# A change to a kernel

A Trainium2 kernel in raw Bass. Each change is traced through the code before it is run; then its result is given, and at the end why.

## The inputs

From the reference program:

~~~python
kernel_name = 'mk_hybrid_d2_jaxref_r8_d1c876'
~~~

The reference program's inputs, by name, type and shape:

~~~text
L0_attn_a_hidden_states: float32 [4, 512, 256]
L0_attn_a_W_in_x: float32 [512, 256]
L0_attn_a_W_in_z: float32 [512, 256]
L0_attn_a_conv_w: float32 [512, 1, 4]
L0_attn_a_conv_b: float32 [512]
L0_attn_a_W_param: float32 [1152, 512]
L0_attn_a_W_dt: float32 [32, 128]
L0_attn_a_b_dt: float32 [32]
L0_attn_a_A_log: float32 [32, 16]
L0_attn_a_D: float32 [512]
L0_attn_a_W_out: float32 [256, 512]
L0_attn_b_ln_q_g: float32 [256]
L0_attn_b_ln_q_b: float32 [256]
L0_attn_b_Wq: float32 [256, 256]
L0_attn_b_bq: float32 [256]
L0_attn_b_ln_kv_g: float32 [256]
L0_attn_b_ln_kv_b: float32 [256]
L0_attn_b_Wkv: float32 [256, 512]
L0_attn_b_bkv: float32 [512]
L0_attn_b_ln_h_g: float32 [16]
L0_attn_b_ln_h_b: float32 [16]
L0_attn_b_Wo: float32 [256, 256]
L0_attn_b_bo: float32 [256]
L0_ffn_router_w: float32 [256, 8]
L0_ffn_w_gate: float32 [8, 256, 128]
L0_ffn_w_up: float32 [8, 256, 128]
L0_ffn_w_down: float32 [8, 128, 256]
L0_ffn_sw_gate: float32 [256, 256]
L0_ffn_sw_up: float32 [256, 256]
L0_ffn_sw_down: float32 [256, 256]
L1_attn_a_q_a_w: float32 [192, 256]
L1_attn_a_q_a_ln_w: float32 [192]
L1_attn_a_q_b_w: float32 [3072, 192]
L1_attn_a_kv_a_w: float32 [1088, 256]
L1_attn_a_kv_a_ln_w: float32 [64]
L1_attn_a_kv_b_w: float32 [4096, 64]
L1_attn_a_o_w: float32 [256, 2048]
L1_attn_a_sp_q_w: float32 [256, 256]
L1_attn_a_sp_k_w: float32 [256, 256]
L1_attn_a_sp_v_w: float32 [256, 256]
L1_attn_a_sp_o_w: float32 [256, 256]
L1_attn_a_gate_w: float32 [2, 256]
L1_attn_a_gate_b: float32 [2]
L1_attn_b_Wq: float32 [256, 256]
L1_attn_b_Wk: float32 [64, 256]
L1_attn_b_Wv: float32 [64, 256]
L1_attn_b_memory: float32 [64, 64]
L1_attn_b_memory_norm: float32 [64, 1]
L1_attn_b_memory_weight: float32 [1]
L1_ffn_gate_w: float32 [16, 256]
L1_ffn_expert_gate_up: float32 [16, 352, 256]
L1_ffn_expert_down: float32 [16, 256, 176]
L1_ffn_shared_gate_up: float32 [1408, 256]
L1_ffn_shared_down: float32 [256, 704]
L1_ffn_shared_gate_vec: float32 [1, 256]
~~~

## The kernel

This version passes the check below. Parts that the changes do not touch are left out, as marked.

~~~python
from contextlib import ExitStack
import numpy as np
import concourse.bass as bass
from concourse import mybir
F32 = mybir.dt.float32
F32R = mybir.dt.float32r
U32 = mybir.dt.uint32
ALU = mybir.AluOpType
ACT = mybir.ActivationFunctionType
AX = mybir.AxisListType
P = 128
D = 256
KD = D // P
NB, L = 4, 512
T = NB * L
QT = L // P
# ... lines 17 to 28 left out
AQ = ANOPE + AROPE
# ... lines 30 to 35 left out
        self.sem, self.table, self.name = sem, table, name
        self.n, self.begin, self.loop = START, START, None
    def enter(self, loop):
        self.loop, self.begin = loop, self.n
# ... lines 40 to 44 left out
    def step(self, what=None):
        self.n += 1
        if what is not None:
            self.table[(self.name, what)] = (self.n, self.loop)
        return 1
# ... lines 50 to 53 left out
    def at(self, what, b=0):
        n, loop = self.table.get((self.name, what), (START + 1, None))
        return n if loop is None else b * self.per(loop) + n
    def begun(self, loop, b):
        return b * self.per(loop) + self.table.get((self.name, "begin", loop), START)
    def last(self, b=0):
        return self.n if self.loop is None else b * self.per(self.loop) + self.n
class Layout:
    def __init__(self, *columns):
        self.at, self.n = {}, 0
# ... lines 64 to 69 left out
    def whole(self, name):
        off, k, n = self.at[name]
        return slice(off, off + k * n)
    def put(self, packed, name, array):
        off, k, n = self.at[name]
        array = np.asarray(array)
        assert array.shape[1] == n and array.shape[0] <= k * P, (name, array.shape)
        for j in range(k):
            rows = array[j * P:(j + 1) * P]
            packed[:rows.shape[0], off + j * n:off + (j + 1) * n] = rows
# ... lines 80 to 98 left out
def build(nc, io, out, plan, table):
    ctx = ExitStack()
    with ctx:
# ... lines 102 to 116 left out
        PE = Count(sem("tensor_done"), table, "PE")
        V = Count(sem("vector_done"), table, "V")
        A = Count(sem("scalar_done"), table, "A")
        G = Count(sem("gpsimd_done"), table, "G")
# ... lines 121 to 141 left out
                    sp.wait_ge(G.sem, G.at(("cut", p - NRAW)))
                sp.dma_start(raw[:, p % NRAW, :n], src).then_inc(raw_in[p % NRAW], 16)
        def cut_pieces(pool, dests, first):
            for i, (nh, hi, nl, lo, before) in enumerate(dests):
# ... lines 146 to 149 left out
                nc.gpsimd.tensor_copy(hi, raw[:, p % NRAW, :nh]).then_inc(G.sem, G.step())
# ... lines 151 to 153 left out
                                            ALU.subtract).then_inc(G.sem, G.step(("cut", p)))
                else:
                    nc.gpsimd.memset(spare[:, :], 0.0).then_inc(G.sem, G.step(("cut", p)))
# ... lines 157 to 160 left out
        def inverse(dve, b, dst, src, turned, agree=32, add=None):
# ... lines 162 to 166 left out
            if add is not None:
                nc.vector.tensor_scalar(to, of, add, None, ALU.add).then_inc(V.sem, V.step())
                dve.wait_ge(V.sem, V.last(b))
                of = to
            nc.vector.reciprocal(to, of).then_inc(V.sem, V.step())
# ... lines 172 to 193 left out
        def ln_vec(dve, space, s, b, tag="", load=True):
# ... lines 195 to 204 left out
            inverse(dve, b, dev, dev, sq[:, 0, :]).then_inc(V.sem, V.step())
# ... lines 206 to 212 left out
            def alloc(name, shape, dt=F32):
                return space.enter_context(nc.sbuf_tensor(f"{name}_{tag}", shape, dt))
            return space, alloc
        def weights(tag, lay, alloc, lo=True):
            hi = alloc(tag + "_hi", [P, lay.n], F32R)
# ... lines 218 to 231 left out
        def mamba():
# ... lines 233 to 241 left out
            XH, XL = alloc("xn_hi", [P, KD, L], F32R), alloc("xn_lo", [P, KD, L], F32R)
# ... lines 243 to 270 left out
                def step(m, b):
                    pe.wait_ge(V.sem, V.at((s, "step lo"), b))
                    if m >= 2:
                        pe.wait_ge(V.sem, V.at((s, "du", m - 2), b))
                        pe.wait_ge(A.sem, A.at((s, "a bar", m - 2), b))
                    nc.tensor.matmul(bank[4 + m % 2], EX[:, m * P:(m + 1) * P], SHI[:, :], start=True, stop=False)
                    nc.tensor.matmul(bank[4 + m % 2], EX[:, m * P:(m + 1) * P], SLO[:, :],
                                     start=False, stop=True).then_inc(PE.sem, PE.step((s, "step", m)))
                pe.wait_ge(G.sem, G.at(("cut", first[s] + npieces - 1)))
# ... lines 280 to 312 left out
            def act(act, s):
                nc.scalar.activation(negA[:, :], c[:, C.whole("A_log")], ACT.Exp).then_inc(A.sem, A.step((s, "exp A")))
                A.enter(s)
                with act.Fori(0, NB) as b:
# ... lines 317 to 329 left out
                    nc.scalar.activation(sp_[:, 0, :], bank[3][0:MH, :], ACT.Abs,
                                         bias=c[0:MH, C.whole("b_dt")]).then_inc(A.sem, A.step())
                    act.wait_ge(A.sem, A.last(b))
                    nc.scalar.activation(sp_[:, 1, :], sp_[:, 0, :], ACT.Exp, scale=-1.0).then_inc(A.sem, A.step((s, "e")))
                    act.wait_ge(V.sem, V.at((s, "1 + e"), b))
                    nc.scalar.activation(sp_[:, 3, :], sp_[:, 2, :], ACT.Ln).then_inc(A.sem, A.step((s, "log")))
                    for m in range(MT):
                        act.wait_ge(PE.sem, PE.at((s, "step", m), b))
                        if m >= 2:
                            act.wait_ge(V.sem, V.at((s, "scan", m - 2), b))
                        nc.scalar.activation(ab[:, m % 2, :], bank[4 + m % 2], ACT.Exp,
                                             scale=negA[:, m:m + 1]).then_inc(A.sem, A.step((s, "a bar", m)))
                A.leave(NB)
            def vec(dve, s):
# ... lines 344 to 349 left out
                with dve.Fori(0, NB) as b:
                    def after_last():
                        dve.wait_ge(V.sem, V.last(b))
# ... lines 353 to 358 left out
                    for m in range(MT):
                        dve.wait_ge(A.sem, A.at((s, "x", m), b))
                        nc.vector.tensor_scalar(cv[:, m, :], pad[:, m, 0:L], c[:, C.of("conv_w", 0, m * MK, m * MK + 1)],
                                                c[:, C.of("conv_b", 0, m, m + 1)], ALU.mult, ALU.add).then_inc(V.sem, V.step())
                        for k in range(1, MK):
                            after_last()
                            nc.vector.scalar_tensor_tensor(cv[:, m, :], pad[:, m, k:k + L], c[:, C.of("conv_w", 0, m * MK + k, m * MK + k + 1)],
                                                           cv[:, m, :], ALU.mult, ALU.add).then_inc(V.sem, V.step((s, "conv", m)))
# ... lines 367 to 375 left out
                    nc.vector.tensor_scalar(sp_[:, 2, :], sp_[:, 1, :], 1.0, None, ALU.add).then_inc(V.sem, V.step((s, "1 + e")))
# ... lines 377 to 385 left out
                    nc.vector.tensor_tensor(sp_[:, 3, :], sp_[:, 3, :], sp_[:, 0, :], ALU.add).then_inc(V.sem, V.step())
# ... lines 387 to 391 left out
                    for m in range(MT):
                        dve.wait_ge(PE.sem, PE.at((s, "step", m), b))
# ... lines 394 to 400 left out
                        nc.vector.tensor_tensor_scan(hs[:, :], ab[:, m % 2, :], bu[:, :], 0.0, ALU.mult,
                                                     ALU.add).then_inc(V.sem, V.step((s, "scan", m)))
# ... lines 403 to 406 left out
                        nc.vector.scalar_tensor_tensor(y1[:, :], u[:, m, :], c[:, C.of("Dp", 0, m, m + 1)], y1[:, :],
                                                       ALU.mult, ALU.add).then_inc(V.sem, V.step())
# ... lines 409 to 416 left out
                    nc.vector.tensor_tensor(x[:, :, bass.ts(b, L)], x[:, :, bass.ts(b, L)], ps[1][:, :, :],
                                            ALU.add).then_inc(V.sem, V.step())
# ... lines 419 to 441 left out
        def front_vec(dve, s, ev, psum, xc, sq, dev, roots):
# ... lines 443 to 451 left out
            elif kind == "xn":
                dve.wait_ge(A.sem, A.at((s, ("dev", b))))
                nc.vector.reciprocal(few[:, 0, :], roots[:, 0, :]).then_inc(V.sem, V.step())
# ... lines 455 to 458 left out
        def cut(pool, s, ev, hi, lo, of, before):
            for other, count in before:
                pool.wait_ge(other.sem, count)
            nc.gpsimd.tensor_copy(hi, of).then_inc(G.sem, G.step())
            pool.wait_ge(G.sem, G.last())
            nc.gpsimd.tensor_tensor(lo, of, hi.bitcast(F32), ALU.subtract).then_inc(G.sem, G.step((s, ev)))
        def ffn(j):
# ... lines 466 to 474 left out
            XH = alloc("xn_hi", [P, KD, T], F32R)
            XL = alloc("xn_lo", [P, KD, T], F32R)
# ... lines 477 to 503 left out
            begin = [(kind, 0) for kinds in chain[:3] for kind in kinds] + [("logits", 0), ("exp", 0)]
# ... lines 505 to 540 left out
            def pool(pool, s):
# ... lines 542 to 551 left out
                for ev in events:
# ... lines 553 to 559 left out
                    elif kind == "lo":
                        pool.wait_ge(A.sem, A.at((s, ("hi", b))))
# ... lines 562 to 565 left out
            def pe(pe, s):
                for ev in events:
# ... lines 568 to 590 left out
                            pe.wait_ge(G.sem, G.at(("cut", first[s] + g * gt + t)))
# ... lines 592 to 608 left out
                    elif kind == "down":
# ... lines 610 to 612 left out
                        if t == 0 and i >= gt:
                            pe.wait_ge(V.sem, V.at((s, ("added", i - 1))))
# ... lines 615 to 618 left out
            def act(act, s):
                for ev in events:
# ... lines 621 to 623 left out
                    elif kind == "exp":
                        act.wait_ge(V.sem, V.at((s, ("logits", b))))
                        nc.scalar.activation(pr, lg[:, :, 0:E], ACT.Exp).then_inc(A.sem, A.step((s, ev)))
                        if j:
                            nc.scalar.activation(st, lg[:, :, E], ACT.Exp, scale=-1.0).then_inc(A.sem, A.step((s, ev)))
# ... lines 629 to 640 left out
            def vec(dve, s):
                def after_last():
                    dve.wait_ge(V.sem, V.last())
                nc.vector.memset(cw, 0.0).then_inc(V.sem, V.step())
                for ev in events:
# ... lines 646 to 660 left out
                    elif kind == "shares":
                        dve.wait_ge(A.sem, A.at((s, ("exp", b))))
                        nc.vector.tensor_reduce(idf[:, :, 1], pr, op=ALU.add, axis=AX.X).then_inc(V.sem, V.step())
                        after_last()
                        nc.vector.reciprocal(idf[:, :, 2], idf[:, :, 1]).then_inc(V.sem, V.step())
                        after_last()
                        nc.vector.tensor_tensor(pr, pr, idf[:, :, 2:3].to_broadcast([P, QT, E]), ALU.mult).then_inc(V.sem, V.step((s, ev)))
                    elif kind == "chosen":
# ... lines 669 to 678 left out
                        for k in range(top):
# ... lines 680 to 682 left out
                            if k:
                                after_last()
                                nc.vector.tensor_tensor(mask, mask, eq, ALU.add).then_inc(V.sem, V.step())
                    elif kind == "combine":
# ... lines 687 to 689 left out
                        nc.vector.tensor_reduce(idf[:, :, 1], mask, op=ALU.add, axis=AX.X).then_inc(V.sem, V.step())
                        after_last()
                        nc.vector.reciprocal(idf[:, :, 2], idf[:, :, 1]).then_inc(V.sem, V.step())
# ... lines 693 to 695 left out
                        if j:
                            nc.vector.tensor_scalar(idf[:, :, 3], st, 1.0, None, ALU.add).then_inc(V.sem, V.step())
                            after_last()
                            nc.vector.reciprocal(cwr[:, :, E], idf[:, :, 3]).then_inc(V.sem, V.step())
# ... lines 700 to 721 left out
                    elif kind == "added":
                        ch = seq[b][1]
                        dve.wait_ge(PE.sem, PE.at((s, ("down", b))))
                        nc.vector.tensor_tensor(x[:, :, ch * L:(ch + 1) * L], x[:, :, ch * L:(ch + 1) * L],
                                                ps[3][:, :, :], ALU.add).then_inc(V.sem, V.step((s, ev)))
# ... lines 727 to 729 left out
        class Heads:
# ... lines 731 to 748 left out
            def put(self, b, j, pos, *evs):
                g = b * self.G4 + j
                if 0 <= g < self.NG:
                    self.slots[g][pos] += evs
# ... lines 753 to 799 left out
            def psum(self, ev):
                return bank[AUXB[self.aux_no[ev] % len(AUXB)]]
# ... lines 802 to 809 left out
            def pe(self, pe, s, ev, stacked):
# ... lines 811 to 840 left out
                if kind in ("ek", "eq"):
                    g, t = ev[1:]
                    hi, lo, pattern = (self.k_tile if kind == "ek" else self.q_tile)(t if kind == "ek" and self.k_tiles else
# ... lines 844 to 871 left out
            def act(self, act, s, ev):
# ... lines 873 to 888 left out
                elif kind == "s":
                    n = self.step_no(*ev[1:])
                    act.wait_ge(PE.sem, PE.at((s, ev)))
                    nc.scalar.activation(self.PB[:, n % 8, :], self.scores(n), ACT.Exp,
                                         scale=self.scale).then_inc(A.sem, A.step((s, ("exp", n))))
# ... lines 894 to 904 left out
            def vec(self, dve, s, ev, turned):
# ... lines 906 to 912 left out
                elif kind == "bias":
# ... lines 914 to 916 left out
                    nc.vector.tensor_tensor(q, q.bitcast(F32), self.psum(ev), ALU.add).then_inc(V.sem, V.step((s, ev)))
                elif kind == "norm":
# ... lines 919 to 924 left out
                    nc.vector.reciprocal(few[:, 0, :], blocks[:, :, width]).then_inc(V.sem, V.step())
# ... lines 926 to 941 left out
        def rotary():
# ... lines 943 to 956 left out
            XH, XL = alloc("xq_hi", [P, KD, L], F32R), alloc("xq_lo", [P, KD, L], F32R)
            VH, VL = alloc("xkv_hi", [P, KD, L], F32R), alloc("xkv_lo", [P, KD, L], F32R)
            CH, CL = alloc("heads_hi", [P, 4, L], F32R), alloc("heads_lo", [P, 4, L], F32R)
            flat = raw[:, :, :].rearrange("p n w -> p (n w)")
            turned, cm, sm, t0, t1, sqh, norm = (flat[:, i * L:(i + 1) * L] for i in range(7))
# ... lines 962 to 971 left out
            def front(b):
# ... lines 973 to 998 left out
            begin = front(0) + sum(pair(0, 0, 2), []) + sum(pair(0, 1, 3), []) + [("v", 0, q) for q in range(QT)]
# ... lines 1000 to 1006 left out
            def pe(pe, s):
                heads.s = s
                pe.wait_ge(G.sem, G.at(("cut", first[s] + npieces - 1)))
                for ev in events:
# ... lines 1011 to 1037 left out
                    elif kind == "qk":
                        i = ev[2]
                        name, hi, lo = ("wq", XH, XL) if i < 2 else ("wk", VH, VL)
# ... lines 1041 to 1063 left out
            def act(act, s):
                for ev in events:
# ... lines 1066 to 1068 left out
                    elif kind == "norms":
                        act.wait_ge(V.sem, V.at((s, ("power", ev[1]))))
                        nc.scalar.activation(roots[:, 1, :], some[:, 1, :], ACT.Sqrt, scale=float(D)).then_inc(A.sem, A.step())
# ... lines 1072 to 1089 left out
                            act.wait_ge(G.sem, G.at((s, ("heads", b if i % 2 else b - 1, i - 1 if i % 2 else i + 1))))
# ... lines 1091 to 1097 left out
                    elif kind == "head affine":
                        b, i = ev[1:]
                        act.wait_ge(G.sem, G.at((s, ("head scaled", b, i))))
                        nc.scalar.activation(rc[:, i // 2, :], rc[:, i // 2, :], ACT.Identity, scale=c[:, C.whole("gh")],
                                             bias=c[:, C.whole("bh")]).then_inc(A.sem, A.step((s, ev)))
                    else:
                        heads.act(act, s, ev)
            def pool(pool, s):
                pool_loads(pool, s)
                for ev in events:
# ... lines 1108 to 1118 left out
                    elif kind == "heads":
                        i = ev[2]
                        cut(pool, s, ev, CH[:, i, :], CL[:, i, :], rc[:, i // 2, :], [(A, A.at((s, ("head affine", b, i))))])
            def vec(dve, s):
                def after_last():
                    dve.wait_ge(V.sem, V.last())
                heads.vec_begin(dve, s)
                dve.wait_ge(G.sem, G.at(("cut", first[s] + npieces - 1)))
# ... lines 1127 to 1129 left out
                for r in (0, 32):
                    nc.vector.tensor_copy(two_rows[r:r + 1, :], ones[r:r + 1, :]).then_inc(V.sem, V.step())
                    nc.vector.tensor_copy(BVR[r:r + 1, :], c[r:r + 1, C.whole("bv")]).then_inc(V.sem, V.step())
                after_last()
                nc.vector.tensor_tensor(BVR[32:33, :], c[32:33, C.whole("bv")], BVR[32:33, :].bitcast(F32),
                                        ALU.subtract).then_inc(V.sem, V.step((s, "bias rows")))
                for ev in events:
# ... lines 1137 to 1141 left out
                    elif kind == "power":
                        dve.wait_ge(A.sem, A.at((s, ("dev", b))))
                        nc.vector.reciprocal(some[:, 0, :], roots[:, 0, :]).then_inc(V.sem, V.step())
# ... lines 1145 to 1148 left out
                    elif kind == "xn":
                        dve.wait_ge(A.sem, A.at((s, ("norms", b))))
                        nc.vector.reciprocal(some[:, 2, :], roots[:, 2, :]).then_inc(V.sem, V.step())
# ... lines 1152 to 1154 left out
                        spread(dve, norm, roots[:, 1, :]).then_inc(V.sem, V.step())
# ... lines 1156 to 1158 left out
                        for m_, t_ in ((cm, "cos"), (sm, "sin")):
                            nc.vector.scalar_tensor_tensor(m_, norm, SD ** -0.25, c[:, C.whole(t_)], ALU.mult,
                                                           ALU.mult).then_inc(V.sem, V.step((s, "turning", b)))
                    elif kind == "qk":
# ... lines 1163 to 1169 left out
                        nc.vector.scalar_tensor_tensor(t0, psum(ev), bias, cm, ALU.add, ALU.mult).then_inc(V.sem, V.step())
                        nc.vector.scalar_tensor_tensor(t1, psum(ev), bias, sm, ALU.add, ALU.mult).then_inc(V.sem, V.step((s, ev)))
# ... lines 1172 to 1177 left out
                    elif kind == "head spread":
                        i = ev[2]
                        dve.wait_ge(A.sem, A.at((s, ("head dev", b, i % 2))))
                        nc.vector.reciprocal(few[:, :, :], head_roots[:, i // 2, :, :]).then_inc(V.sem, V.step())
                        spread(dve, z[:, i // 2, :], few[:, :, :].rearrange("p n c -> p (n c)"), SD).then_inc(V.sem, V.step((s, ev)))
                        after_last()
                    elif kind == "out":
                        m = ev[2]
                        dve.wait_ge(PE.sem, PE.at((s, ev)))
                        nc.vector.scalar_tensor_tensor(x[:, m, b * L:(b + 1) * L], psum(ev), c[:, C.of("bo", 0, m, m + 1)],
                                                       x[:, m, b * L:(b + 1) * L], ALU.add, ALU.add).then_inc(V.sem, V.step((s, ev)))
# ... lines 1189 to 1191 left out
        def pattern():
# ... lines 1193 to 1204 left out
            XH, XL = alloc("xn_hi", [P, KD, L], F32R), alloc("xn_lo", [P, KD, L], F32R)
            CH, CL = alloc("heads_hi", [P, 4, L], F32R), alloc("heads_lo", [P, 4, L], F32R)
            gt_ = alloc("gate", [P, 2, L])
            gated = alloc("gated", [P, KD, L])
            SEL = {"q": [lambda t: HS[:, H.of("qh", t)], lambda t: HS[:, H.of("ql", t)]],
                   "k": [lambda t: HS[:, H.of("kh", t)], lambda t: HS[:, H.of("kl", t)]],
                   "ident": HS[:, H.whole("ident")]}
            heads = Heads(alloc, SH, SD, 64, lambda h: h, SD ** -0.5,
                          lambda t: (CH[:, t // 4, :], CL[:, t // 4, :], t % 4),
                          lambda t: (CH[:, 2 + t // 4, :], CL[:, 2 + t // 4, :], t % 4), 0, c, C, SEL)
            space.close()
            OH, OL, G4 = heads.OH, heads.OL, heads.G4
            front = ("mean", "squared", "var", "dev", "xn", "xn cut")
            gate = ("gate", "gate exp", "gate spread")
            for b in range(1, NB):
                for pos, kind in zip((2, 3, 5, 6, 9, 10), front):
# ... lines 1221 to 1223 left out
                for j, pos, i in ((1, 8, 0), (2, 2, 2), (2, 8, 1), (3, 2, 3)):
                    heads.put(b - 1, j, pos, ("qk", b, i))
# ... lines 1226 to 1230 left out
            begin = [(kind, 0) for kind in front] + [("qk", 0, i) for i in (0, 2, 1, 3)] + [("v", 0, q) for q in range(QT)]
            begin += [(kind, 0) for kind in gate]
            heads.schedule(begin, [("out", NB - 1, 0), ("out", NB - 1, 1)],
                           {"mean": V, "var": V, "qk": V, "gate": V, "v": A, "out": V})
            events, psum = heads.events, heads.psum
            def stacked(ev):
                g, t = ev[1:]
                b, i = g // G4, ((g % G4) * heads.tiles + t) // 4 + (2 if ev[0] == "ek" else 0)
                return [(V, (heads.s, ("qk", b, i)))]
# ... lines 1240 to 1245 left out
            def pe(pe, s):
                heads.s = s
                pe.wait_ge(G.sem, G.at(("cut", first[s] + npieces - 1)))
                for ev in events:
# ... lines 1250 to 1259 left out
                    elif kind in ("qk", "v", "gate"):
# ... lines 1261 to 1271 left out
                    elif kind == "qk":
# ... lines 1273 to 1293 left out
            def act(act, s):
                for ev in events:
# ... lines 1296 to 1298 left out
                    elif kind == "gate exp":
                        act.wait_ge(V.sem, V.at((s, ("gate", ev[1]))))
                        nc.scalar.activation(roots[:, 1, :], columns_of(sq[:, 1, :])[:, 0, :], ACT.Exp,
                                             bias=gd[:, KD:KD + 1]).then_inc(A.sem, A.step((s, ev)))
                    elif kind == "qk":
                        act.wait_ge(PE.sem, PE.at((s, ev)))
                        nc.scalar.activation(CH[:, ev[2], :], psum(ev), ACT.Copy).then_inc(A.sem, A.step((s, "hi", ev)))
                    else:
                        heads.act(act, s, ev)
            def pool(pool, s):
                pool_loads(pool, s)
                for ev in events:
                    if ev[0] == "o cut":
                        heads.pool(pool, s, ev, KD)
                    elif ev[0] == "xn cut":
                        b = ev[1]
                        before = [(V, V.at((s, ("xn", b))))]
                        if b:
                            before.append((PE, PE.at(later(PE, (s, ("v", b - 1, QT - 1)), (s, ("gate", b - 1)), (s, ("qk", b - 1, 3))))))
                        cut(pool, s, ev, XH[:, :, :], XL[:, :, :], xc[:, :, :], before)
            def vec(dve, s):
                def after_last():
                    dve.wait_ge(V.sem, V.last())
                heads.vec_begin(dve, s)
                gw = c[:, C.whole("gatew")].rearrange("p (k g) -> p k g", k=KD)
# ... lines 1324 to 1331 left out
                for ev in events:
# ... lines 1333 to 1340 left out
                    elif kind == "gate spread":
                        dve.wait_ge(A.sem, A.at((s, ("gate exp", b))))
                        nc.vector.tensor_scalar(few[:, 1, :], roots[:, 1, :], 1.0, None, ALU.add).then_inc(V.sem, V.step())
                        after_last()
                        nc.vector.reciprocal(few[:, 0, :], few[:, 1, :]).then_inc(V.sem, V.step())
                        spread(dve, gt_[:, b % 2, :], few[:, 0, :]).then_inc(V.sem, V.step((s, ev)))
                        after_last()
                    elif kind == "qk":
                        i = ev[2]
                        dve.wait_ge(A.sem, A.at((s, "hi", ev)))
                        nc.vector.tensor_tensor(CL[:, i, :], psum(ev), CH[:, i, :].bitcast(F32), ALU.subtract).then_inc(V.sem, V.step((s, ev)))
# ... lines 1352 to 1360 left out
        def latent():
# ... lines 1362 to 1376 left out
            XH, XL = alloc("xn_hi", [P, KD, L], F32R), alloc("xn_lo", [P, KD, L], F32R)
            MH_, ML_ = alloc("qmid_hi", [P, 2, L], F32R), alloc("qmid_lo", [P, 2, L], F32R)
            KH, KL = alloc("k_hi", [P, 2, 2, L], F32R), alloc("k_lo", [P, 2, 2, L], F32R)
            QH, QL = alloc("q_hi", [P, 2, 2, L], F32R), alloc("q_lo", [P, 2, 2, L], F32R)
# ... lines 1381 to 1399 left out
            def put(g, pos, *evs):
                if 0 <= g < PAIRS:
                    slots[g][pos] += evs
            for g in range(PAIRS):
# ... lines 1404 to 1425 left out
                put(n, 12, ("norm", g))
# ... lines 1427 to 1436 left out
                if p == 0 and b + 1 < NB:
# ... lines 1438 to 1446 left out
                    put(g + 6, 5, ("power", b + 1, 0))
                    put(g + 6, 6, ("power", b + 1, 1))
                    put(g + 6, 7, ("mid dev", b + 1))
                    put(g + 6, 9, ("scale", b + 1))
# ... lines 1451 to 1453 left out
            events += [("mid", 0, m) for m in range(3)] + [("kp", 0), ("mid squared", 0), ("power", 0, 0), ("power", 0, 1),
                                                           ("mid dev", 0), ("scale", 0), ("mid cut", 0), ("tokens", 0)]
# ... lines 1456 to 1470 left out
            events += [("norm", PAIRS - 1), ("out", PAIRS // 2 - 1, 0), ("out", PAIRS // 2 - 1, 1), ("tail", NB - 1)]
            reader = {"mean": V, "var": V, "mid": A, "power": V, "tokens": A, "gate": V, "kp": A, "qp": A, "qn": V, "mx": V,
# ... lines 1473 to 1485 left out
                sp.wait_ge(G.sem, G.at(("cut", first[s] + npieces - 1)))
# ... lines 1487 to 1500 left out
            def pool(pool, s):
                stage_start(pool, s)
                cut_pieces(pool, d1, first[s])
                for ev in events:
                    kind = ev[0]
                    if kind in ("kp", "qp"):
# ... lines 1507 to 1510 left out
                        nc.gpsimd.tensor_tensor(to, rope_in, c[:, C.whole("cos")], ALU.mult).then_inc(G.sem, G.step((s, "rope read", ev)))
                        pool.wait_ge(swapped, 64 * (n + 1))
                        nc.gpsimd.tensor_tensor(swap, swap, c[:, C.whole("sin")], ALU.mult).then_inc(G.sem, G.step())
                        pool.wait_ge(G.sem, G.last())
                        nc.gpsimd.tensor_tensor(to, to, swap, ALU.add).then_inc(G.sem, G.step((s, "rope", ev)))
                    elif kind in ("xn cut", "mid cut"):
                        b = ev[1]
                        hi, lo = (XH, XL) if kind == "xn cut" else (MH_, ML_)
                        pool.wait_ge(V.sem, V.at((s, ("xn" if kind == "xn cut" else "scale", b))))
# ... lines 1520 to 1522 left out
                        nc.gpsimd.tensor_copy(hi[:, :, :], xc[:, :, :]).then_inc(G.sem, G.step())
                        pool.wait_ge(G.sem, G.last())
                        nc.gpsimd.tensor_tensor(lo[:, :, :], xc[:, :, :], hi[:, :, :].bitcast(F32),
# ... lines 1526 to 1530 left out
                    elif kind == "pattern":
                        b = ev[1]
                        pool.wait_ge(fetched, 16 * (b + 1) + START)
                        nc.gpsimd.tensor_tensor(x[:, :, b * L:(b + 1) * L], x[:, :, b * L:(b + 1) * L], pat,
                                                ALU.add).then_inc(G.sem, G.step((s, ev)))
            def pe(pe, s):
                pe.wait_ge(G.sem, G.at(("cut", first[s] + npieces - 1)))
# ... lines 1538 to 1560 left out
                for ev in events:
# ... lines 1562 to 1572 left out
                    elif kind == "power":
                        pe.wait_ge(G.sem, G.at((s, ("mid squared", ev[1]))))
                    elif kind == "tokens":
                        by_vec.append((s, ("scale", ev[1])))
# ... lines 1577 to 1597 left out
                    elif kind == "out":
                        by_vec.append((s, ("norm", 2 * ev[1] + 1)))
# ... lines 1600 to 1616 left out
                    elif kind == "power" and ev[2] == 0:
                        for k in range(2):
                            last = nc.tensor.matmul(bank[slot(ev)], ones[:, :], sq[:, k, :], start=k == 0, stop=k == 1)
                    elif kind == "power":
                        last = nc.tensor.matmul(bank[slot(ev)], ones[:, :], dev, start=True, stop=True)
                    elif kind == "tokens":
                        for q in range(QT):
                            last = nc.tensor.transpose(bank[slot(ev)][:, q * P:(q + 1) * P], lat[:, q * P:(q + 1) * P],
                                                       c[:, C.whole("ident")])
# ... lines 1626 to 1628 left out
                    elif kind in ("kp", "qp", "qn"):
                        p = ev[1] % HP
                        for k in range(2):
# ... lines 1632 to 1636 left out
                            hi, lo = (XH, XL) if kind == "kp" else (MH_, ML_)
                            last = mm3(bank[slot(ev)], wh, wl, hi[:, k, :], lo[:, k, :], k == 0, k == 1)
# ... lines 1639 to 1664 left out
            def act(act, s):
                for ev in events:
# ... lines 1667 to 1678 left out
                    elif kind == "mid dev":
                        act.wait_ge(V.sem, V.at((s, ("power", ev[1], 1))))
                        for k, size in ((0, AQR), (1, 2 * AKR)):
                            nc.scalar.activation(roots[:, 1 + k, :], sq[:, k, :].rearrange("p (c r) -> p c r", r=32)[:, :, 0], ACT.Sqrt,
                                                 bias=eps_rms[:, :], scale=1.0 / size).then_inc(A.sem, A.step((s, ev)))
# ... lines 1684 to 1688 left out
                    elif kind == "gate exp":
                        act.wait_ge(V.sem, V.at((s, ("gate", ev[1]))))
                        nc.scalar.activation(roots[:, 3, :], sq[:, 1, :].rearrange("p (c r) -> p c r", r=32)[:, :, 0], ACT.Exp,
# ... lines 1692 to 1702 left out
                    elif kind == "s" and ev[3]:
                        n = ev[1] * QT + ev[2]
                        act.wait_ge(PE.sem, PE.at((s, ev)))
                        nc.scalar.activation(PB[:, n % 2, :, :], ps[n % 2][:, :, :], ACT.Exp,
                                             scale=AQ ** -0.5).then_inc(A.sem, A.step((s, ("exp", n))))
                    elif kind == "sums":
                        g = ev[1]
                        act.wait_ge(PE.sem, PE.at((s, ("pv", g, QT - 1, 1))))
                        if g:
                            act.wait_ge(V.sem, V.at((s, ("norm", g - 1))))
# ... lines 1713 to 1716 left out
            def vec(dve, s):
                def after_last():
                    dve.wait_ge(V.sem, V.last())
                nc.vector.memset(MB[:, :, :].bitcast(F32), 0.0).then_inc(V.sem, V.step())
                nc.vector.memset(VT[:, :, :, :], 1.0).then_inc(V.sem, V.step())
                nc.vector.tensor_copy(IDR[:, :], c[:, C.whole("ident")]).then_inc(V.sem, V.step())
                nc.vector.memset(ONR[:, :, :].bitcast(F32), 0.0).then_inc(V.sem, V.step())
                gw = c[:, C.whole("gatew")].rearrange("p (k g) -> p k g", k=KD)
# ... lines 1725 to 1756 left out
                for ev in events:
# ... lines 1758 to 1767 left out
                    elif kind == "xn":
                        dve.wait_ge(A.sem, A.at((s, ("dev", ev[1]))))
                        nc.vector.reciprocal(few[:, 0, :], roots[:, 0, :]).then_inc(V.sem, V.step())
# ... lines 1771 to 1774 left out
                    elif kind == "power":
                        dve.wait_ge(PE.sem, PE.at((s, ev)))
                        nc.vector.transpose(sq[:, ev[2], :], bank[slot(ev)]).then_inc(V.sem, V.step((s, ev)))
                    elif kind == "scale":
                        dve.wait_ge(A.sem, A.at((s, ("mid dev", ev[1]))))
                        nc.vector.reciprocal(few[:, :, :], roots[:, 1:3, :]).then_inc(V.sem, V.step())
# ... lines 1781 to 1783 left out
                        nc.vector.scalar_tensor_tensor(lat, lat, c[:, C.whole("kvln")], dev, ALU.mult, ALU.mult).then_inc(V.sem, V.step())
# ... lines 1785 to 1790 left out
                    elif kind == "gate":
                        dve.wait_ge(A.sem, A.at((s, ("gate exp", ev[1]))))
                        nc.vector.tensor_scalar(few[:, 1, :], roots[:, 3, :], 1.0, None, ALU.add).then_inc(V.sem, V.step())
                        after_last()
                        nc.vector.reciprocal(few[:, 0, :], few[:, 1, :]).then_inc(V.sem, V.step())
# ... lines 1796 to 1820 left out
                    elif kind in ("kl", "ql"):
                        g = ev[1]
                        hi, lo, of = (KH, KL, kt_) if kind == "kl" else (QH, QL, qt_)
                        dve.wait_ge(V.sem, V.at((s, (kind[0] + "c", g))))
                        for i in (0, 1):
                            r = slice(64 - 64 * i, 128 - 64 * i)
                            nc.vector.tensor_tensor(lo[r, g % 2, i, :], of[r, :], hi[r, g % 2, i, :].bitcast(F32),
# ... lines 1828 to 1844 left out
                    elif kind == "norm":
# ... lines 1846 to 1849 left out
                        nc.vector.reciprocal(few[:, 0, :], turn_.rearrange("p (c r) -> p c r", r=32)[:, :, 0]).then_inc(V.sem, V.step())
# ... lines 1851 to 1860 left out
                    elif kind == "out":
                        pp, m = ev[1:]
                        dve.wait_ge(PE.sem, PE.at((s, ev)))
                        if pp % (HP // 2):
                            nc.vector.tensor_tensor(main[:, m, :], main[:, m, :], bank[slot(ev)], ALU.add).then_inc(V.sem, V.step((s, ev)))
                        else:
                            nc.vector.tensor_copy(main[:, m, :], bank[slot(ev)]).then_inc(V.sem, V.step((s, ev)))
                    elif kind == "tail":
# ... lines 1869 to 1874 left out
                        nc.vector.tensor_tensor(x[:, :, b * L:(b + 1) * L], x[:, :, b * L:(b + 1) * L], main[:, :, :],
                                                ALU.add).then_inc(V.sem, V.step((s, ev)))
            return {"sync": sync, "pool": pool, "pe": pe, "act": act, "vec": vec, "pieces": npieces}
        def grouped():
# ... lines 1879 to 1883 left out
            HS, _, p2, d2 = weights("h_grouped", H, alloc, lo=False)
            sync, pool_loads = stage_loads("grouped", c, p1 + p2, d1 + d2)
            npieces = len(p1) + len(p2)
            roots = alloc("roots", [P, 1, L // 32])
            xc, sq, dev = alloc("xc", [P, KD, L]), alloc("sq", [P, KD, L]), alloc("dev", [P, L])[:, :]
            turned = alloc("o_turned", [P, L])[:, :]
# ... lines 1890 to 1896 stand in the diff
                   "ident": HS[:, H.whole("ident")]}
            heads = Heads(alloc, BQ * BH, BD, 32, lambda h: h % BH, BD ** -0.5,
                          lambda t: (CH[:, t // 4, :], CL[:, t // 4, :], t % 4),
                          lambda t: (CH[:, 2, :], CL[:, 2, :], t), BH // 4, c, C, SEL)
            space.close()
            OH, OL, G4 = heads.OH, heads.OL, heads.G4
# ... lines 1903 to 1914 stand in the diff
                    heads.put(b - 1, j + 1, 5, *a[2])
                for j, pos, q in ((4, 2, 0), (4, 5, 1), (5, 2, 2), (5, 5, 3)):
                    heads.put(b - 1, j, pos, ("v", b, q))
            for b in range(NB):
# ... lines 1919 to 1926 stand in the diff
            def stacked(ev):
                g, t = ev[1:]
                b, i = g // G4, 2 if ev[0] == "ek" else (g % G4) // 4
                return [(V, (heads.s, ("qk", b, i)))]
            def pe(pe, s):
                heads.s = s
                pe.wait_ge(G.sem, G.at(("cut", first[s] + npieces - 1)))
                for ev in events:
# ... lines 1935 to 1938 left out
                    if kind not in heads.reader:
                        continue
                    b, by_act, by_vec = ev[1], [], []
                    heads.free(s, ev, by_act, by_vec)
                    if kind == "var":
                        by_act.append((s, ("squared", b)))
# ... lines 1945 to 1951 stand in the diff
                        pe.wait_ge(A.sem, A.at(later(A, *by_act)))
                    if by_vec:
                        pe.wait_ge(V.sem, V.at(later(V, *by_vec)))
                    if kind in ("mean", "var"):
                        last = front_pe(pe, s, ev, psum(ev), sq)
                    elif kind == "qk":
# ... lines 1958 to 1961 left out
                    elif kind in ("memory", "memory norm"):
                        last = nc.tensor.matmul(psum(ev), c[:, C.whole("mem" if kind == "memory" else "memn")], el, start=True, stop=True)
# ... lines 1964 to 1977 left out
            def act(act, s):
                nc.scalar.activation(mix[:, 2:3], c[:, C.whole("memw")], ACT.Exp, scale=-1.0).then_inc(A.sem, A.step((s, "exp w")))
                for ev in events:
                    kind = ev[0]
                    if kind in ("squared", "dev"):
                        front_act(act, s, ev, xc, sq, roots)
# ... lines 1984 to 1998 stand in the diff
                pool_loads(pool, s)
                for ev in events:
                    if ev[0] == "o cut":
                        g = ev[1]
                        b, i = divmod(g, G4)
                        before = [(V, V.at((s, ("norm", g))))]
                        if b:
                            before.append((PE, PE.at((s, ("out", b - 1, i // HALF)))))
                        cut(pool, s, ev, OH[:, i, :], OL[:, i, :], heads.REC[:, g % 2, :], before)
                    elif ev[0] == "xn cut":
                        b = ev[1]
                        before = [(V, V.at((s, ("xn", b))))]
# ... lines 2011 to 2019 stand in the diff
                heads.vec_begin(dve, s)
                dve.wait_ge(A.sem, A.at((s, "exp w")))
                nc.vector.tensor_scalar(mix[:, 2:3], mix[:, 2:3], 1.0, None, ALU.add).then_inc(V.sem, V.step())
                after_last()
                nc.vector.reciprocal(mix[:, 0:1], mix[:, 2:3]).then_inc(V.sem, V.step())
                after_last()
                nc.vector.tensor_scalar(mix[:, 1:2], mix[:, 0:1], -1.0, 1.0, ALU.mult, ALU.add).then_inc(V.sem, V.step((s, "mix")))
                for ev in events:
                    kind, b = ev[:2]
                    if kind in ("mean", "var", "xn"):
                        if kind == "mean" and b:
                            dve.wait_ge(G.sem, G.at((s, ("xn cut", b - 1))))
                        front_vec(dve, s, ev, psum(ev) if kind != "xn" else None, xc, sq, dev, roots)
# ... lines 2033 to 2051 stand in the diff
                        after_last()
                        nc.vector.reciprocal(few[:, 0, :], columns_of(dev)[:, 0, :]).then_inc(V.sem, V.step())
                        spread(dve, inverse_, few[:, 0, :]).then_inc(V.sem, V.step())
                        after_last()
                    elif kind == "memory":
                        m = ev[2]
                        dve.wait_ge(PE.sem, PE.at((s, ev)))
                        nc.vector.scalar_tensor_tensor(am[:, b % 2, m, :], psum(ev), mix[:, 0:1], inverse_, ALU.mult,
                                                       ALU.mult).then_inc(V.sem, V.step((s, ev)))
# ... lines 2061 to 2072 stand in the diff
        makers = {
            "ffn0": lambda: ffn(0),
            "ffn1": lambda: ffn(1),
            "mamba": mamba,
            "rotary": rotary,
            "pattern": pattern,
# ... lines 2079 to 2082 left out
        first = [sum(st["pieces"] for st in stages[:s]) for s in range(len(stages))]
# ... lines 2084 to 2197 left out
    heads = w.shape[0] // width
# ... lines 2199 to 2298 left out
def host_grouped(arrays, put):
# ... lines 2300 to 2319 left out
    for i in range(P // KV):
        mem[i * KV:(i + 1) * KV, i * KV:(i + 1) * KV] = a["memory"]
# ... lines 2322 to 2342 left out
    def put(name, a):
        arrays[name] = np.ascontiguousarray(a)
# ... lines 2345 to 2358 left out
~~~

## The check

Each version is built for the chip and then run in the instruction-level simulator with its race detector on. The run must end, and the outputs must be finite and agree with the reference within bounds. A version can fail by a data race, a semaphore race, a deadlock, NaN or inf, wrong values, a read of memory that it has not written, or a refusal by the build. The simulator fills memory that was never written with NaN and refuses most reads of bytes that still belong to an earlier tile. The race detector takes semaphore waits and drains, with what follows from them, as order. Queue order serves between TensorE's matmuls and transposes, except in the row-tile case below; on another engine it does not order a compute instruction's write after an earlier compute instruction's read, whatever the distance. It also counts as data races, when nothing orders them, two engines on one PSUM bank and 32-partition quadrant, reads included; two matmuls from different row tiles of one tiling mode into one bank and quadrant; and two Pool instructions in which different Q7 cores both read or both write the same 16 partitions, the cores being counted from each operand's start partition. A wait on an engine's compute instruction covers its earlier compute instructions. Most reads of SBUF or PSUM bytes last written under another tensor's name are refused, padding included.

## Change 1, to the kernel above

~~~diff
--- before.py
+++ after.py
@@ -1890,7 +1890,8 @@
             XH, XL = alloc("xn_hi", [P, KD, L], F32R), alloc("xn_lo", [P, KD, L], F32R)
             CH, CL = alloc("heads_hi", [P, 3, L], F32R), alloc("heads_lo", [P, 3, L], F32R)
             mix = alloc("mix", [P, 3])
-            negative, positive, el, t0, inverse_ = (alloc(n, [P, L])[:, :] for n in ("negative", "positive", "elu", "t0", "inverse"))
+            whole, negative, half_tanh, power, el, inverse_ = (alloc(n, [P, L])[:, :] for n in (
+                "whole", "negative", "half_tanh", "power", "elu", "inverse"))
             am = alloc("memory_out", [P, 2, KD, L])
             SEL = {"q": [lambda t: HS[:, H.of("qh", t)], lambda t: HS[:, H.of("ql", t)]],
                    "k": [lambda t: HS[:, H.of("kh", t)], lambda t: HS[:, H.of("kl", t)]],
@@ -1903,12 +1904,13 @@
             HALF = G4 // KD
             front = ("mean", "squared", "var", "dev", "xn", "xn cut")
             def memory(b, m):
-                return [[("qk", b, m), ("tanh", b, m)], [("elu", b, m), ("elu sum", b, m)], [("memory norm", b, m), ("memory", b, m)]]
+                return [[("qk", b, m), ("tanh", b, m)], [("elu", b, m)],
+                        [("memory norm", b, m), ("memory", b, m), ("memory added", b, m)]]
             for b in range(1, NB):
                 for pos, kind in zip((2, 3, 5, 6, 9, 10), front):
                     heads.put(b - 1, 0, pos, (kind, b))
                 heads.put(b - 1, 1, 2, ("qk", b, 2))
-                for m, j in ((0, 2), (1, 6)):
+                for m, j in ((0, 3), (1, 6)):
                     a = memory(b, m)
                     heads.put(b - 1, j, 2, *a[0])
                     heads.put(b - 1, j, 9, *a[1])
@@ -1919,8 +1921,13 @@
                 heads.put(b, HALF, 8, ("out", b, 0))
                 if b + 1 < NB:
                     heads.put(b + 1, 0, 8, ("out", b, 1))
-            begin = [(kind, 0) for kind in front] + [("qk", 0, 2)] + sum(memory(0, 0), []) + sum(memory(0, 1), [])
-            begin += [("v", 0, q) for q in range(QT)]
+            a0, a1 = memory(0, 0), memory(0, 1)
+            heads.put(0, 0, 8, *a0[1])
+            heads.put(0, 1, 5, *a0[2])
+            heads.put(0, 1, 8, *a1[0])
+            heads.put(0, 2, 3, *a1[1])
+            heads.put(0, 2, 9, *a1[2])
+            begin = [(kind, 0) for kind in front] + [("qk", 0, 2)] + a0[0] + [("v", 0, q) for q in range(QT)]
             heads.schedule(begin, [("out", NB - 1, 1)],
                            {"mean": V, "var": V, "qk": V, "memory": V, "memory norm": V, "v": A, "out": V})
             events, psum = heads.events, heads.psum
@@ -1945,7 +1952,7 @@
                     elif kind in ("qk", "v"):
                         pe.wait_ge(G.sem, G.at((s, ("xn cut", b))))
                     elif kind in ("memory", "memory norm"):
-                        pe.wait_ge(G.sem, G.at((s, ("elu sum",) + ev[1:])))
+                        pe.wait_ge(G.sem, G.at((s, ("elu",) + ev[1:])))
                     elif kind == "out":
                         pe.wait_ge(G.sem, G.at((s, ("o cut", b * G4 + (ev[2] + 1) * HALF - 1))))
                     if by_act:
@@ -1984,15 +1991,11 @@
                     elif kind == "qk":
                         act.wait_ge(PE.sem, PE.at((s, ev)))
                         nc.scalar.activation(CH[:, ev[2], :], psum(ev), ACT.Copy).then_inc(A.sem, A.step((s, "hi", ev)))
-                        if ev[2] < 2:
-                            if ev[1] or ev[2]:
-                                act.wait_ge(G.sem, G.at((s, ("elu sum", ev[1], 0) if ev[2] else ("elu sum", ev[1] - 1, 1))))
-                            nc.scalar.activation(positive, psum(ev), ACT.Relu).then_inc(A.sem, A.step((s, "hi", ev)))
                     elif kind == "tanh":
-                        act.wait_ge(V.sem, V.at((s, ("qk",) + ev[1:])))
-                        if ev[1] or ev[2]:
-                            act.wait_ge(PE.sem, PE.at((s, ("memory", ev[1], 0) if ev[2] else ("memory", ev[1] - 1, 1))))
-                        nc.scalar.activation(el, negative, ACT.Tanh, scale=0.5).then_inc(A.sem, A.step((s, ev)))
+                        act.wait_ge(G.sem, G.at((s, ("tanh",) + ev[1:])))
+                        nc.scalar.activation(half_tanh, negative, ACT.Tanh, scale=0.5).then_inc(A.sem, A.step())
+                        nc.scalar.activation(power, negative, ACT.Exp).then_inc(A.sem, A.step())
+                        nc.scalar.activation(whole, whole, ACT.Relu).then_inc(A.sem, A.step((s, ev)))
                     else:
                         heads.act(act, s, ev)
             def pool(pool, s):
@@ -2011,9 +2014,28 @@
                         if b:
                             before.append((PE, PE.at(later(PE, (s, ("v", b - 1, QT - 1)), (s, ("qk", b - 1, 1))))))
                         cut(pool, s, ev, XH[:, :, :], XL[:, :, :], xc[:, :, :], before)
-                    elif ev[0] == "elu sum":
-                        pool.wait_ge(V.sem, V.at((s, ("elu",) + ev[1:])))
-                        nc.gpsimd.tensor_tensor(el, t0, positive, ALU.add).then_inc(G.sem, G.step((s, ev)))
+                    elif ev[0] == "tanh":
+                        m = ev[2]
+                        pool.wait_ge(V.sem, V.at((s, ("qk",) + ev[1:])))
+                        pool.wait_ge(G.sem, G.last())
+                        nc.gpsimd.tensor_tensor(whole, CH[:, m, :].bitcast(F32), CL[:, m, :].bitcast(F32), ALU.add).then_inc(G.sem, G.step())
+                        pool.wait_ge(G.sem, G.last())
+                        nc.gpsimd.tensor_scalar(negative, whole, 0.0, None, ALU.min).then_inc(G.sem, G.step((s, ev)))
+                    elif ev[0] == "elu":
+                        b, m = ev[1:]
+                        pool.wait_ge(A.sem, A.at((s, ("tanh", b, m))))
+                        nc.gpsimd.tensor_scalar(power, power, 1.0, None, ALU.add).then_inc(G.sem, G.step())
+                        pool.wait_ge(G.sem, G.last())
+                        nc.gpsimd.tensor_tensor(half_tanh, half_tanh, power, ALU.mult).then_inc(G.sem, G.step())
+                        pool.wait_ge(G.sem, G.last())
+                        if b or m:
+                            pool.wait_ge(PE.sem, PE.at((s, ("memory", b, 0) if m else ("memory", b - 1, 1))))
+                        nc.gpsimd.tensor_tensor(el, whole, half_tanh, ALU.add).then_inc(G.sem, G.step((s, ev)))
+                    elif ev[0] == "memory added":
+                        b, m = ev[1:]
+                        pool.wait_ge(V.sem, V.at((s, ("memory", b, m))))
+                        nc.gpsimd.tensor_tensor(x[:, m, b * L:(b + 1) * L], x[:, m, b * L:(b + 1) * L], am[:, b % 2, m, :],
+                                                ALU.add).then_inc(G.sem, G.step((s, ev)))
             def vec(dve, s):
                 def after_last():
                     dve.wait_ge(V.sem, V.last())
@@ -2033,19 +2055,7 @@
                     elif kind == "qk":
                         i = ev[2]
                         dve.wait_ge(A.sem, A.at((s, "hi", ev)))
-                        if i < 2:
-                            nc.vector.tensor_scalar(negative, psum(ev), 0.0, None, ALU.min).then_inc(V.sem, V.step())
                         nc.vector.tensor_tensor(CL[:, i, :], psum(ev), CH[:, i, :].bitcast(F32), ALU.subtract).then_inc(V.sem, V.step((s, ev)))
-                    elif kind == "elu":
-                        m = ev[2]
-                        dve.wait_ge(A.sem, A.at((s, ("tanh", b, m))))
-                        if b or m:
-                            dve.wait_ge(G.sem, G.at((s, ("elu sum", b, 0) if m else ("elu sum", b - 1, 1))))
-                        nc.vector.tensor_scalar(t0, el, -1.0, 1.0, ALU.mult, ALU.add).then_inc(V.sem, V.step())
-                        after_last()
-                        nc.vector.reciprocal(t0, t0).then_inc(V.sem, V.step())
-                        after_last()
-                        nc.vector.scalar_tensor_tensor(t0, el, 2.0, t0, ALU.mult, ALU.mult).then_inc(V.sem, V.step((s, ev)))
                     elif kind == "memory norm":
                         dve.wait_ge(PE.sem, PE.at((s, ev)))
                         nc.vector.transpose(dev, psum(ev)).then_inc(V.sem, V.step((s, ev)))
@@ -2061,12 +2071,9 @@
                     elif kind == "out":
                         m = ev[2]
                         dve.wait_ge(PE.sem, PE.at((s, ev)))
-                        after_last()
-                        nc.vector.scalar_tensor_tensor(am[:, b % 2, m, :], psum(ev), mix[:, 1:2], am[:, b % 2, m, :], ALU.mult,
-                                                       ALU.add).then_inc(V.sem, V.step((s, ev)))
-                        after_last()
-                        nc.vector.tensor_tensor(x[:, m, b * L:(b + 1) * L], x[:, m, b * L:(b + 1) * L], am[:, b % 2, m, :],
-                                                ALU.add).then_inc(V.sem, V.step())
+                        dve.wait_ge(G.sem, G.at((s, ("memory added", b, m))))
+                        nc.vector.scalar_tensor_tensor(x[:, m, b * L:(b + 1) * L], psum(ev), mix[:, 1:2],
+                                                       x[:, m, b * L:(b + 1) * L], ALU.mult, ALU.add).then_inc(V.sem, V.step((s, ev)))
                     else:
                         heads.vec(dve, s, ev, turned)
             return {"sync": sync, "pool": pool, "pe": pe, "act": act, "vec": vec, "pieces": npieces}
~~~

### Trace

1. Hunks in order.
- Allocation: `negative, positive, el, t0, inverse_` becomes `whole, negative, half_tanh, power, el, inverse_`, five [P, L] fp32 tiles to six.
- `memory(b, m)`: the "elu sum" event goes, and "memory added" is appended.
- Slots for b >= 1: m = 0 moves from j = 2 to j = 3.
- Block 0: most of `memory(0, 0)` and all of `memory(0, 1)` leave `begin` for heads slots 0, 1 and 2.
- PE: "memory" and "memory norm" wait on G "elu".
- ACT: Relu out of PSUM is removed; "tanh" now issues Tanh, Exp and Relu on SBUF.
- Pool: new branches "tanh", "elu" and "memory added".
- Vector: the `min` and the "elu" branch are removed; "out" waits on G "memory added" and accumulates straight into `x`.

2. Space. The extra tile is 512 * 4 = 2048 bytes per partition. The total cannot be formed from the printed lines, so it is left there.

3. Is the formula right? For v < 0, tanh(v/2) = (e^v - 1)/(e^v + 1). `power` becomes e^v + 1, so the product is e^v - 1, and `whole` after Relu is 0. For v >= 0, `negative` is 0, tanh gives 0 and the product is 0, so `el` = v. This equals the old value 2t/(1 - t) plus Relu. The split pair CH + CL restores the projection closely. The values agree.

4. Are the new Pool operands legal? `CH`, `CL`, `whole`, `power`, `half_tanh`, `x` and `am` are all SBUF, and Pool is barred from PSUM. `whole` and `negative` are written by Pool before ACT reads them, through `act.wait_ge(G.sem, G.at((s, ("tanh",) + ev[1:])))`. `CL` is written by Vector "qk", on which Pool waits; that Vector step itself waited on the ACT copy into `CH`, so both inputs are covered. No unwritten read appears.

5. Do the scratch tiles get overwritten early? Take m = 0, then m = 1. Pool "tanh" (0, 1) rewrites `whole` after `pool.wait_ge(G.sem, G.last())`, which covers the `el` addition of "elu" (0, 0). ACT's reads of `negative` were covered by Pool's "elu" wait on A "tanh". ACT's next write of `half_tanh` waits on G "tanh" (0, 1), later than the last read. `el` is guarded by the PE wait on "memory" (0, 0), which follows "memory norm" in PE order. These accesses are ordered.

6. Now the order of block 0's events. Slots are numbered `g = b * self.G4 + j`, and each holds positions. Puts affecting the first two slots:
- Slot 0: from b = 1, `heads.put(b - 1, 0, pos, (kind, b))` gives mean 2, squared 3, var 5, dev 6, xn 9, "xn cut" (1) at 10. New: "elu" (0, 0) at 8.
- Slot 1: `heads.put(b - 1, 1, 2, ("qk", b, 2))` gives ("qk", 1, 2) at 2. New: memory norm, memory and memory added for (0, 0) at 5; ("qk", 0, 1) and ("tanh", 0, 1) at 8.
- `begin` holds front(0), ("qk", 0, 2), ("qk", 0, 0), ("tanh", 0, 0) and the four v events.

The body of `heads.schedule` is left out; the positions are read as ascending order within ascending slots, as the staging of front at 2, 3, 5, 6, 9, 10 needs.

7. Question: ("qk", 0, 1) reads XH and XL of block 0. Does it still come before they are overwritten by "xn cut" (1)? XH and XL are single buffers, `alloc("xn_hi", [P, KD, L], F32R)`. The cut at slot 0 position 10 stands ahead of ("qk", 0, 1) at slot 1 position 8 in the event list. Pool's guard for b = 1 is
`before.append((PE, PE.at(later(PE, (s, ("v", b - 1, QT - 1)), (s, ("qk", b - 1, 1))))))`.
It names ("v", 0, 3) and ("qk", 0, 1). The v event is in `begin`; the qk event is in slot 1, so the later is ("qk", 0, 1). Pool therefore waits for PE's count at ("qk", 0, 1). That prevents the overwrite, so stale or wrong XH is not the result. What matters next is whether PE can reach that matmul.

8. PE walks the same `events` in order. Slot 1 position 2 is ("qk", 1, 2), before position 8. Its wait is
`elif kind in ("qk", "v"): pe.wait_ge(G.sem, G.at((s, ("xn cut", b))))` with b = 1.
So PE stops there until Pool has finished "xn cut" (1). Pool stops in "xn cut" (1) until PE has finished ("qk", 0, 1), which lies behind ("qk", 1, 2) in PE's stream. Neither increment can be issued first:
- PE: waits G >= count(xn cut 1), then would do qk (0, 1).
- Pool: waits PE >= count(qk 0, 1), then would do xn cut (1).

Each queue's waits block what follows, and both counts come from the table of the actual program, so no smaller count satisfies them. Other increments cannot stand in, since each semaphore is counted by its own engine's steps.

9. Could the old code meet this? There ("qk", 0, 1) was in `begin` through `sum(memory(0, 1), [])`, ahead of every slot. For b = 2 the guard names ("qk", 1, 1), placed at slot j = 6 of block 0, ahead of "xn cut" (2) in block 1's slot 0. The middle and last blocks are fine; only block 0 breaks.

10. Remaining places. `am[b % 2]` is rewritten by Vector two blocks later, after "out" waited on G "memory added". In "out", Pool's write of `x` is ordered before Vector's read by that same wait. Pool "memory added" waits on V "memory". ACT's copy into `CH[:, m]` for the next block follows PE qk (b+1, m), and PE had waited for G "elu" (b, m), so Pool's earlier read of CH is done. No race turns up before the stall.

11. Weighing: the circular wait between PE at ("qk", 1, 2) and Pool at "xn cut" (1) holds on every timing. The added tile and the new Pool accesses bring nothing that is met earlier on the printed lines. The remaining doubt is the unprinted scheduling body and the space total. The forecast is a deadlock in the grouped stage.

Verdict before the run: it deadlocks (chance of passing: 4 in 100).

### Result

The version deadlocked.

~~~text
DeadlockException: Deadlock detected!
simulate(): machine quiescent with 28 timeline(s) still parked — deadlock:
  core 0 I-16766: parked on SemWait { wait: SyncWait { sync_type: semaphore, id: 103, ant_name: Some("gpsimd_done"), wait_mode: sem_ge_imm, wait_value: Some(4741), wait_reg: None }, receive_overhead_ns: 12 }
  core 0 I-2340: parked on SemWait { wait: SyncWait { sync_type: semaphore, id: 100, ant_name: Some("tensor_done"), wait_mode: sem_ge_imm, wait_value: Some(7452), wait_reg: None }, receive_overhead_ns: 35 }
  core 0 I-27043: parked on SemWait { wait: SyncWait { sync_type: semaphore, id: 100, ant_name: Some("tensor_done"), wait_mode: sem_ge_imm, wait_value: Some(7430), wait_reg: None }, receive_overhead_ns: 8 }
[cut]
~~~

## Trying a fix

Steps 7 and 8 already found it. Likely I-16766, on "gpsimd_done" for 4741, is PE at ("qk", 1, 2), and I-2340, on "tensor_done" for 7452, is Pool at "xn cut" (1). The message is cut after I-27043, which waits for 7430.

~~~diff
--- before.py
+++ after.py
@@ -1925,8 +1925,8 @@
             heads.put(0, 0, 8, *a0[1])
             heads.put(0, 1, 5, *a0[2])
-            heads.put(0, 1, 8, *a1[0])
+            heads.put(0, 1, 8, a1[0][1])
             heads.put(0, 2, 3, *a1[1])
             heads.put(0, 2, 9, *a1[2])
-            begin = [(kind, 0) for kind in front] + [("qk", 0, 2)] + a0[0] + [("v", 0, q) for q in range(QT)]
+            begin = [(kind, 0) for kind in front] + [("qk", 0, 2)] + a0[0] + [a1[0][0]] + [("v", 0, q) for q in range(QT)]
             heads.schedule(begin, [("out", NB - 1, 1)],
                            {"mean": V, "var": V, "qk": V, "memory": V, "memory norm": V, "v": A, "out": V})
~~~

With ("qk", 0, 1) in `begin`, every block 0 reader of XH and XL precedes "xn cut" (1), so its guard names a matmul that PE reaches first. ("tanh", 0, 1) stays in slot 1, after "elu" (0, 0), so the scratch tiles keep their order. Building got as far as simulation, so space fits. The auxiliary PSUM banks are numbered anew by unprinted code, and a race behind the stall could still show; both seem less likely than a pass. Chance of passing: 86 in 100.

The patched version passed the check.

The run confirms that the stall is gone and that no second fault shows in the simulator; the patched version was not run on a chip. The patch cures the fault and leaves Pool's guard as it was. It gives up the later slot of one projection: ("qk", 0, 1) is back in `begin`, as before the change. That the auxiliary PSUM banks are numbered anew rests on left-out lines.

## Why change 1 failed

The rule comes from the code: each engine walks `events` in order, and its waits block what follows. So an event that a guard names has to stand, on its own engine, ahead of any event that waits for what the guard holds back. Before the change, `sum(memory(0, 1), [])` in `begin` kept ("qk", 0, 1) ahead of every slot. A chip would hang too, as the Trainium skill's page "Debugging Trainium Hangs" lists unsatisfiable semaphore waits as a cause; that was not run.

The trace in hindsight. Steps 7 and 8 decided it, and they hold. Recounted, the positions agree with the puts, and the m = 1 slot j = 6 of block 0 does precede the cut for b = 2. Step 6 rested on the left-out body of `heads.schedule`, reading positions as ascending; the deadlock and the patched version, which moves only this event, support that reading. The patched version also settles the space doubt of step 2, since it keeps the sixth [P, L] tile and passes, and it bears out steps 3 to 5 and 10 as far as the simulator goes.

To carry over. When a software-pipelined schedule moves an event from the prologue into a later slot, list every wait that names it and check that it still precedes, on its own engine, any event that needs what the waiting engine has yet to do. Here that was the next block's projection, which needs the refilled single buffer.
